# A change to a kernel

A Trainium2 kernel in Tile for eight cores. Each change is traced through the code before it is run; then its result is given, and at the end why.

## The inputs

From the reference program:

~~~python
kernel_name = 'mk_decoder_postln_d1_seqx_r8_4365b9'
~~~

The reference program's inputs, by name, type and shape, before any split over the cores:

~~~text
x: bfloat16 [8, 128, 128]
ctx_1024: bfloat16 [8, 77, 128]
L0_attn_w_qkv: bfloat16 [128, 3072]
L0_attn_w_conv: bfloat16 [16, 1, 13, 1]
L0_attn_w_fc: bfloat16 [1024, 128]
L0_attn_b_fc: bfloat16 [128]
L0_ffn_gate_w: bfloat16 [128, 8]
L0_ffn_w1: bfloat16 [8, 128, 512]
L0_ffn_b1: bfloat16 [8, 512]
L0_ffn_w2: bfloat16 [8, 512, 128]
L0_ffn_b2: bfloat16 [8, 128]
~~~

## The kernel

This version passes the check below.

~~~python
from concourse import mybir
import concourse.bass as bass
from concourse.libnrt import PhysicalAddress
from concourse.replica_groups import get_dma_mask_from_physical, logical_to_physical_core_id
F32 = mybir.dt.float32
F32R = mybir.dt.float32r
BF = mybir.dt.bfloat16
U32 = mybir.dt.uint32
ALU = mybir.AluOpType
ACTF = mybir.ActivationFunctionType
AX = mybir.AxisListType
PSUM = bass.MemoryType.PSUM
ET = mybir.EngineType
def input_shard_spec():
    ax = ("core_a", "core_b", "hbm")
    return {"x": (ax, None, None), "ctx_1024": (ax, None, None)}
def kernel(tc, ins, outs):
    nc = tc.nc
    with tc.tile_pool(name="sb", bufs=1) as sb, tc.tile_pool(name="pv", bufs=1, space=PSUM) as pvp, tc.tile_pool(
        name="ps", bufs=1, space=PSUM
    ) as psp:
        with tc.manual_schedule(engines={ET.PE, ET.DVE, ET.Activation, ET.Pool, ET.SP}):
            body(tc, nc, ins, outs, sb, pvp, psp)
def body(tc, nc, ins, outs, sb, pvp, psp):
    x = ins["x"].rearrange("o t d -> (o t) d")
    ctx = ins["ctx_1024"].rearrange("o t d -> (o t) d")
    wqkv = ins["L0_attn_w_qkv"]
    wconv = ins["L0_attn_w_conv"].rearrange("h a k b -> h (a k b)")
    wfc = ins["L0_attn_w_fc"]
    bfc = ins["L0_attn_b_fc"]
    gate = ins["L0_ffn_gate_w"]
    w1 = ins["L0_ffn_w1"]
    b1 = ins["L0_ffn_b1"]
    w2 = ins["L0_ffn_w2"]
    b2 = ins["L0_ffn_b2"]
    out = outs[0]
    V, S, G, T, Y = nc.vector, nc.scalar, nc.gpsimd, nc.tensor, nc.sync
    def st(shape, dt, name):
        return sb.tile(shape, dt, name=name)
    def ps(shape, name, slot):
        return psp.tile(shape, F32, name=name, tag=slot)
    def q32(k):
        return slice(32 * k, 32 * k + 32)
    def bc4(t):
        return t[:].rearrange("p (o j) -> p o j", o=1).to_broadcast([128, 4, 32])
    def free(later, earlier):
        tc.declare_no_dep(later.ins, earlier.ins, reason="both only read PSUM")
    def row3(ap):
        return ap.rearrange("p (n o) -> p n o", o=1)
    def last_bc(ap, n, k):
        return ap.rearrange("p (n o) -> p n o", o=1).to_broadcast([128, n, k])
    x_sb = st([128, 128], BF, "x_sb")
    Y.dma_start(out=x_sb[:], in_=x[:, :])
    wk = st([128, 1024], BF, "wk")
    S.dma_start(out=wk[:], in_=wqkv[:, 1024:2048])
    wq = st([128, 1024], BF, "wq")
    Y.dma_start(out=wq[:], in_=wqkv[:, 0:1024])
    wc_sb = st([16, 13], BF, "wc_sb")
    Y.dma_start(out=wc_sb[:], in_=wconv[:, :])
    wv = st([128, 1024], BF, "wv")
    Y.dma_start(out=wv[:], in_=wqkv[:, 2048:3072])
    wfc_sb = st([128, 8, 128], BF, "wfc_sb")
    Y.dma_start(out=wfc_sb[:], in_=wfc.rearrange("(c p) o -> p c o", p=128))
    ctx_sb = st([77, 128], BF, "ctx_sb")
    Y.dma_start(out=ctx_sb[:], in_=ctx[:, :])
    bfc_sb = st([128, 1], BF, "bfc_sb")
    Y.dma_start(out=bfc_sb[:], in_=bfc.rearrange("(d o) -> d o", o=1))
    b16 = st([128, 4], BF, "b16")
    Y.dma_start(out=b16[:], in_=b1[6].rearrange("(c p) -> p c", p=128))
    gate_sb = st([128, 8], BF, "gate_sb")
    Y.dma_start(out=gate_sb[:], in_=gate[:, :])
    b1_sb = st([128, 8, 128], BF, "b1_sb")
    b2_sb = st([128, 8, 128], BF, "b2_sb")
    eye3 = st([128, 288], BF, "eye3")
    klBD = st([128, 8, 2, 32], F32, "klBD")
    qlBD = st([128, 8, 128], F32R, "qlBD")
    uBD = st([128, 8, 128], F32R, "uBD")
    wtile = st([128, 512], BF, "wtile")
    V.memset(wtile[:], 0.0)
    def fill(p, *cols):
        for n in cols:
            T.matmul(p[:, 0:n], lhsT=wtile[:, 0:128], rhs=wtile[:, 0:n], start=True, stop=True)
    def warm(name, slot, *cols):
        fill(ps([128, 512], name, slot), *cols)
    G.memset(eye3[:], 0.0)
    G.affine_select(out=eye3[:, 0:128], in_=eye3[:, 0:128], compare_op=ALU.not_equal, fill=1.0, base=0,
                    pattern=[[-1, 128]], channel_multiplier=1)
    G.affine_select(out=eye3[:, 160:288], in_=eye3[:, 160:288], compare_op=ALU.not_equal, fill=1.0, base=-127,
                    pattern=[[1, 128]], channel_multiplier=1)
    V.memset(klBD[:], 0.0)
    V.reduce_max(out=eye3[:, 128:160], in_=eye3[:, 0:128].rearrange("p (m l) -> p m l", l=4), axis=AX.X)
    V.memset(qlBD[:].bitcast(F32), 0.0)
    idf = st([128, 128], F32, "idf")
    V.tensor_copy(idf[:], eye3[:, 0:128])
    iq = st([128, 32], F32, "iq")
    iq35 = st([128, 32], F32, "iq35")
    iq6 = st([128, 32], F32, "iq6")
    iq275 = st([128, 32], F32, "iq275")
    i35, i6875, i275 = bc4(iq35), bc4(iq6), bc4(iq275)
    bones = st([128, 4, 32], F32, "bones")
    qsum = st([128, 4], F32, "qsum")
    aTI = st([128, 4, 64], F32, "aTI")
    onesf = st([1, 128], F32, "onesf")
    def small_consts():
        V.reduce_sum(out=qsum[:], in_=idf[:].rearrange("p (a b) -> p a b", a=4), axis=AX.X)
        V.reduce_sum(out=iq[:], in_=idf[:].rearrange("p (a b) -> p b a", a=4), axis=AX.X)
        V.tensor_scalar(iq35[:], iq[:], -3.5, None, ALU.mult)
        V.tensor_scalar(iq6[:], iq[:], 0.6875, None, ALU.mult)
        V.tensor_scalar(iq275[:], iq[:], 2.75, None, ALU.mult)
        V.tensor_copy(aTI[:, :, 32:64], bc4(iq))
        V.memset(onesf[:], 1.0)
    G.memset(uBD[:].bitcast(F32), 0.0)
    zero = st([128, 1024], BF, "zero")
    G.memset(zero[:].bitcast(F32), 0.0)
    G.memset(b1_sb[:].bitcast(F32), 0.0)
    G.memset(b2_sb[:].bitcast(F32), 0.0)
    mhalf = st([128, 1], F32, "mhalf")
    G.memset(mhalf[:], -0.5)
    euler = st([128, 1], F32, "euler")
    G.memset(euler[:], 2.718281828459045)
    onesb = st([128, 128], BF, "onesb")
    G.memset(onesb[:], 0.0)
    G.memset(onesb[0:1, :], 1.0)
    wpad = st([16, 256], F32, "wpad")
    G.memset(wpad[:], 0.0)
    idr = st([128, 128], F32R, "idr")
    G.tensor_copy(idr[:], eye3[:, 0:128])
    wpad_d = nc.dram_tensor("wpad_d", [16, 256], F32)
    tmat = st([128, 16, 128], F32, "tmat")
    cproj = st([128, 128], BF, "cproj")
    ctxP = st([128, 128], BF, "ctxP")
    ctxTr = st([128, 128], F32R, "ctxTr")
    ctxc = st([128, 128], F32R, "ctxc")
    ind4 = st([128, 4, 128], BF, "ind4")
    EPSC = (128 * 1e-5) ** 0.5
    epsc = st([1, 1], F32, "epsc")
    c1 = st([128, 128], F32R, "c1")
    bfcb = st([128, 128], BF, "bfcb")
    def pool_consts():
        G.tensor_copy(wpad[:, 121:134], wc_sb[:, ::-1])
        G.tensor_scalar(wpad[:, 127:128], wpad[:, 127:128], 1.0, None, ALU.add)
        Y.dma_start(out=wpad_d[:, :], in_=wpad[:])
        Y.dma_start(out=b1_sb[0:4], in_=b1.rearrange("e (c f) -> c e f", c=4))
        Y.dma_start(out=b2_sb[0:1], in_=b2.rearrange("(o e) d -> o e d", o=1))
        G.tensor_copy(bones[:], last_bc(qsum[:], 4, 32))
        G.tensor_scalar(cproj[:], idf[:], -1.0 / 128, None, ALU.add)
        G.memset(ctxP[:], 0.0)
        G.memset(ctxTr[:].bitcast(F32), 0.0)
        G.memset(ctxc[:].bitcast(F32), 0.0)
        G.memset(epsc[:], EPSC)
    def banks(n, name, bank):
        return pvp.tile([128, n, 512], F32, name=name, tag=name, offset=2048 * bank)
    sim2 = banks(1, "sim2", 0)
    warm("warm0", "s3", 512, 512, 512, 512)
    xt_ps = ps([128, 288], "xt_ps", "s0")
    T.matmul(xt_ps[:], lhsT=x_sb[:], rhs=eye3[:], start=True, stop=True)
    warm("warm1", "s3", 512, 512)
    xlhi = st([128, 32], BF, "xlhi")
    V.tensor_copy(xlhi[:], xt_ps[:, 128:160])
    xllo = st([128, 32], BF, "xllo")
    V.tensor_tensor(xllo[:], xt_ps[:, 128:160], xlhi[:], op=ALU.subtract)
    small_consts()
    pool_consts()
    xt = st([128, 128], BF, "xt")
    S.copy(xt[:], xt_ps[:, 0:128])
    xtr = st([128, 128], BF, "xtr")
    S.copy(xtr[:], xt_ps[:, 160:288])
    kl_ps = ps([128, 8, 32], "kl_ps", "s1")
    ql_ps = [ps([128, 4, 32], "qla_ps", "s2"), ps([128, 4, 32], "qlb_ps", "s0")]
    def land_mm(p, w, cs):
        for k, c in enumerate(cs):
            T.matmul(p[:, k, :], lhsT=w[:, c * 128 : (c + 1) * 128], rhs=xlhi[:], start=True, stop=False)
            T.matmul(p[:, k, :], lhsT=w[:, c * 128 : (c + 1) * 128], rhs=xllo[:], start=False, stop=True)
    land_mm(kl_ps, wk, range(8))
    land_mm(ql_ps[0], wq, range(4))
    land_mm(ql_ps[1], wq, range(4, 8))
    ck0 = S.activation(klBD[0:64, :, 0, :], kl_ps[0:64], ACTF.Copy, scale=0.25)
    ck1 = V.tensor_scalar(klBD[64:128, :, 1, :], kl_ps[64:128], 0.25, None, ALU.mult)
    free(ck1, ck0)
    qlT = st([128, 8, 32], F32, "qlT")
    V.tensor_scalar(qlT[:, 0:4, :], ql_ps[0][:], 1.0 / 32, None, ALU.mult)
    S.activation(qlT[:, 4:8, :], ql_ps[1][:], ACTF.Copy, scale=1.0 / 32)
    kT = st([128, 8, 128], F32R, "kT")
    qT = st([128, 8, 128], F32R, "qT")
    v_sb = st([128, 1024], F32R, "v_sb")
    def proj_mm(name, w, rhs, hf, slot):
        p = ps([128, 4, 128], f"{name}{hf}", slot)
        for c in range(4):
            T.matmul(p[:, c, :], lhsT=w[:, (hf * 4 + c) * 128 : (hf * 4 + c + 1) * 128], rhs=rhs, start=True, stop=True)
        return p
    def v_mm(hf, slot):
        p = ps([128, 512], f"v{hf}", slot) if isinstance(slot, str) else slot
        T.matmul(p[:], lhsT=xt[:], rhs=wv[:, hf * 512 : hf * 512 + 512], start=True, stop=True)
        return p
    k0 = proj_mm("kT", wk, xt[:], 0, "s3")
    for c in range(8):
        T.matmul(sim2[q32(c % 4), 0, (c // 4) * 64 : (c // 4) * 64 + 64], lhsT=qlT[:, c, :],
                 rhs=klBD[:, c].rearrange("p e j -> p (e j)"), start=True, stop=True)
    s2 = sim2[:, 0, 0:128].rearrange("p (g j) -> p g j", j=32)
    mx2 = st([128, 4], F32, "mx2")
    V.tensor_reduce(mx2[:], s2, axis=AX.X, op=ALU.max)
    a_A = st([128, 4, 32], F32, "a_A")
    V.tensor_tensor(a_A[:], s2, last_bc(mx2[:], 4, 32), op=ALU.subtract)
    k1 = proj_mm("kT", wk, xt[:], 1, "s0")
    for e in range(2):
        dst = qlBD[64 * e : 64 * e + 64].rearrange("p (g b) (t e i) -> p g (b t) e i", b=2, t=2, e=2)[:, :, 0::3, e, :]
        S.copy(dst, qlT[64 * e : 64 * e + 64].rearrange("p (g b) i -> p g b i", b=2))
    S.copy(kT[:, 0:4, :], k0[:])
    S.activation(a_A[:], a_A[:], ACTF.Exp)
    S.copy(kT[:, 4:8, :], k1[:])
    al_ps = ps([128, 512], "al_ps", "s1")
    fill(al_ps, 512)
    p3 = ps([128, 4, 128], "sim3", "s2")
    def sim3_mm(lo, hi):
        for g in range(lo, hi):
            for b in range(2):
                T.matmul(p3[:, g, :], lhsT=qlBD[:, 2 * g + b, :], rhs=kT[:, 2 * g + b, :], start=b == 0, stop=b == 1)
    sim3_mm(0, 2)
    qp0 = proj_mm("qT", wq, xtr[:], 0, "s3")
    S.copy(qT[:, 0:4, :], qp0[:])
    kl8 = st([128, 8, 64], F32R, "kl8")
    G.tensor_scalar(kl8[:], klBD[:].rearrange("p c e j -> p c (e j)"), 0.125, None, ALU.mult)
    sm2 = st([128, 4], F32, "sm2")
    V.reduce_sum(out=sm2[:], in_=a_A[:], axis=AX.X)
    V.reciprocal(sm2[:], sm2[:])
    an = st([128, 4, 32], F32, "an")
    V.tensor_tensor(an[:], a_A[:], last_bc(sm2[:], 4, 32), op=ALU.mult)
    sim3_mm(2, 4)
    T.matmul(al_ps[:, 0:128], lhsT=bones[:].rearrange("p r j -> p (r j)"), rhs=an[:].rearrange("p g j -> p (g j)"),
             start=True, stop=True)
    V.transpose(aTI[:, :, 0:32], an[:])
    mine = st([128, 1], F32, "mine")
    V.reduce_max(out=mine[:], in_=al_ps[:, 0:128], axis=AX.X)
    every = st([1, 32], F32, "every")
    with tc.collective(replica_groups=[list(range(8))], shared_outs=[every[:]], sems=1) as cc:
        (recv,) = cc.sems
        inc = cc.remote_dma_broadcast_einops(every[:], mine[0:128:32, :], remote_sem=recv, repeat="R p f -> S f (R p)")
        cc.wait_inc(recv, inc, acquire=[every[:]])
    grid = [(r, g) for r in range(4) for g in range(4)]
    ss = banks(4, "ss", 0)
    for r, g in grid:
        T.matmul(ss[q32(g), r, 64:128], lhsT=aTI[q32(r), g, 0:32], rhs=aTI[q32(r), g, :], start=True, stop=True)
    p1 = ps([128, 16, 32], "sim1", "s3")
    def sim1_mm(lo, hi):
        for c in range(lo, hi):
            T.matmul(p1[:, 2 * c : 2 * c + 2, :].rearrange("p e j -> p (e j)"), lhsT=qT[:, c, :], rhs=kl8[:, c, :],
                     start=True, stop=True)
    sim1_mm(0, 4)
    ba_ps = ps([128, 4, 32], "ba_ps", "s0")
    for g, r in grid:
        T.matmul(ba_ps[q32(r), g, :], lhsT=aTI[q32(r), g, 0:32], rhs=aTI[q32(r), g, 0:32], start=True, stop=True)
    X = st([128, 4, 64], F32, "X0")
    S.copy(X[:], ss[:, :, 64:128])
    r0 = [banks(2, "r0a", 0), banks(2, "r0b", 2)]
    for g, r in grid:
        T.matmul(r0[g // 2][q32(r), g % 2, 0:64], lhsT=X[q32(g), r, 0:32], rhs=X[q32(g), r, :], start=True, stop=True)
    nm3 = st([128, 4], F32, "nm3")
    sm3 = st([128, 4], F32, "sm3")
    a3 = st([128, 4, 128], F32, "a3")
    V.tensor_reduce(nm3[:], p3[:], axis=AX.X, op=ALU.max, negate=True)
    XA = st([128, 4, 64], F32, "XA")
    V.tensor_scalar(XA[:, :, 32:64], an[:], -3.5, None, ALU.mult)
    V.tensor_scalar(XA[:, :, 0:32], ba_ps[:], -3.5, None, ALU.mult)
    mx1 = st([128, 16], F32, "mx1")
    V.reduce_max(out=mx1[:, 0:8], in_=p1[:, 0:8, :], axis=AX.X)
    c2 = st([128, 128], F32R, "c2")
    iota8 = st([128, 8], F32, "iota8")
    gatef = st([128, 8], F32, "gatef")
    b16f = st([128, 4], F32, "b16f")
    wfs = st([128, 8], F32, "wfs")
    wtr = st([128, 8, 64], F32, "wtr")
    G.memset(ind4[:].bitcast(F32), 0.0)
    G.affine_select(out=ind4[:], in_=ind4[:], compare_op=ALU.not_equal, fill=1.0, base=0,
                    pattern=[[-1, 4], [0, 128]], channel_multiplier=1)
    G.iota(iota8[:], pattern=[[1, 8]], base=0, channel_multiplier=0, allow_small_or_imprecise_dtypes=True)
    G.tensor_copy(gatef[:], gate_sb[:])
    G.tensor_copy(b16f[:], b16[:])
    def wtr_half(n):
        G.tensor_tensor(wtr[:, :, 0:n], wtr[:, :, 0:n], wtr[:, :, n : 2 * n], op=ALU.add)
    w1_sb = st([128, 8, 512], BF, "w1_sb")
    w2_sb = st([128, 8, 4, 128], BF, "w2_sb")
    G.tensor_copy(tmat[0:1, :, 0:1], row3(every[:, 0:16]))
    Y.dma_start(out=tmat[:], in_=bass.AP(wpad_d, 0, [[1, 128], [256, 16], [1, 128]]))
    G.tensor_copy(w1_sb[0:1, :, 0:1], row3(every[:, 0:8]))
    G.tensor_copy(w2_sb[0:1, :, 0, 0:1], row3(every[:, 0:8]))
    for hf in range(2):
        e4 = slice(hf * 4, hf * 4 + 4)
        Y.dma_start(out=w1_sb[:, e4, :], in_=w1[e4].rearrange("e d f -> d e f"))
        Y.dma_start(out=w2_sb[:, e4], in_=w2[e4].rearrange("e (c f) o -> f e c o", c=4))
    land = nc.dram_tensor("land", [1024, 128], BF)
    G.tensor_tensor(zero[0:1, 0:1], zero[0:1, 0:1], every[:, 0:1], op=ALU.mult)
    Y.dma_start(out=land[:, :].rearrange("(p a) d -> p (a d)", p=128), in_=zero[:])
    G.tensor_copy(bfcb[:], bfc_sb[:].to_broadcast([128, 128]))
    G.tensor_tensor(wtr[:], wfc_sb[:, :, 0:64], wfc_sb[:, :, 64:128], op=ALU.add)
    for n in (32, 16, 8, 4, 2):
        wtr_half(n)
    G.tensor_tensor(row3(wfs[:]), wtr[:, :, 0:1], wtr[:, :, 1:2], op=ALU.add)
    G.tensor_scalar(wfs[:], wfs[:], 1.0 / 128, None, ALU.mult)
    def a3_exp(g):
        S.activation(a3[:, g, :], p3[:, g, :], ACTF.Exp, bias=nm3[:, g : g + 1], accum_out=sm3[:, g : g + 1])
    a3_exp(0)
    a3_exp(1)
    T.matmul(al_ps[:, 128:160], lhsT=onesf[:], rhs=every[:], start=True, stop=True)
    qp1 = proj_mm("qT", wq, xtr[:], 1, "s0")
    sc = st([128, 4], F32, "sc")
    mx, al, na4, a84 = (sc[:, k : k + 1] for k in range(4))
    V.reduce_max(out=mx, in_=al_ps[:, 128:160], axis=AX.X)
    V.reciprocal(al, mx)
    fill(al_ps, 512, 512)
    a3_exp(2)
    a3_exp(3)
    Y84 = st([128, 4, 32], F32, "Y84")
    P84 = st([128, 4, 32], F32, "P84")
    S.activation(a84, al, ACTF.Copy, scale=0.84375)
    S.activation(Y84[:], X[:, :, 0:32], ACTF.Copy, scale=a84)
    S.copy(qT[:, 4:8, :], qp1[:])
    S.activation(P84[:], X[:, :, 32:64], ACTF.Copy, scale=0.84375)
    hold = {}
    a1 = st([128, 16, 32], F32, "a1")
    a3r = st([128, 4, 128], F32R, "a3r")
    a3t = st([128, 4, 128], F32R, "a3t")
    sm1 = st([128, 16], F32, "sm1")
    a1n = st([128, 16, 32], F32, "a1n")
    A = st([128, 4, 128], F32R, "A")
    wff = st([128, 8, 128], F32R, "wff")
    f_B = st([128, 4, 128], F32, "f_B")
    def a3t_mm(lo, hi):
        for g in range(lo, hi):
            T.matmul(hold["a3t"][:, g * 128 : g * 128 + 128], lhsT=a3r[:, g, :], rhs=idr[:], start=True, stop=True)
    def u_mm(lo, hi):
        if lo == 0:
            hold["u"] = ps([128, 8, 64], "u_ps", "s1")
        for c in range(lo, hi):
            T.matmul(hold["u"][:, c, :], lhsT=v_sb[:, c * 128 : (c + 1) * 128],
                     rhs=a3t[:, c // 2, (c % 2) * 64 : (c % 2) * 64 + 64], start=True, stop=True)
    def f_mm(lo, hi):
        if lo == 0:
            hold["f"] = ps([128, 4, 128], "pf", "s2")
        for r in range(lo, hi):
            for b in range(2):
                T.matmul(hold["f"][:, r, :], lhsT=uBD[:, r + 4 * b, :], rhs=wff[:, r + 4 * b, :], start=b == 0, stop=b == 1)
    def at_mm(lo, hi):
        for g in range(lo, hi):
            for r in range(4):
                c, e = 4 * (g // 2) + r, g % 2
                T.matmul(hold["at3" if g == 3 else "at"][q32(r), g * 128 : g * 128 + 128], lhsT=a1n[:, 2 * c + e, :], rhs=tmat[:, 2 * c + e, :],
                         start=True, stop=True)
    def consts(k):
        if k == 0:
            cx_ps = hold["cx"] = hold["w"]
            T.matmul(cx_ps[:, 0:77], lhsT=ctx_sb[:], rhs=eye3[0:77, 0:77], start=True, stop=True)
            S.copy(ctxP[:, 0:77], cx_ps[:, 0:77])
            G.tensor_copy(ctxTr[:, 0:77], ctxP[:, 0:77])
        elif k == 1:
            T.matmul(hold["cx"][0:77, 128:256], lhsT=ctxP[:, 0:77], rhs=cproj[:], start=True, stop=True)
        else:
            S.copy(ctxc[0:77, :], hold["cx"][0:77, 128:256])
    def c1_init():
        c1_ps = hold["c1"]
        T.matmul(c1_ps[:, 0:128], lhsT=xt[:], rhs=cproj[:], start=True, stop=False)
        T.matmul(c1_ps[:, 0:128], lhsT=bfcb[:], rhs=cproj[:], start=False, stop=False)
    def u_evac():
        prev = None
        for b in range(2):
            for e in range(2):
                t = 2 * b + e
                cur = (V.tensor_copy if e else S.copy)(uBD[64 * e : 64 * e + 64, 4 * b : 4 * b + 4, 32 * t : 32 * t + 32],
                                                       hold["u"][64 * e : 64 * e + 64, 4 * b : 4 * b + 4, 32 * e : 32 * e + 32])
                if prev is not None:
                    free(cur, prev)
                prev = cur
    def gapA(it):
        if it == 1:
            hold["v1"] = v_mm(1, "s1")
            fill(hold["a3t"], 512)
        elif it == 2:
            c1_init()
            hold["at"] = ps([128, 512], "at_ps", "s3")
            fill(hold["at"], 512, 512)
        elif it == 3:
            u_mm(5, 8)
            fill(hold["at"], 512)
        elif it == 4:
            at_mm(2, 3)
            f_mm(0, 1)
        elif it == 5:
            f_mm(2, 4)
    def gapB(it):
        if it == 0:
            hold["v0"] = v_mm(0, "s0")
            sim1_mm(4, 8)
            hold["a3t"] = ps([128, 512], "a3t_ps", "s2")
            fill(hold["a3t"], 512)
        elif it == 1:
            a3t_mm(0, 4)
            hold["c1"] = ps([128, 129], "c1_ps", "s0")
            T.matmul(hold["c1"][:, 128:129], lhsT=onesf[:], rhs=epsc[:], start=True, stop=True)
        elif it == 2:
            u_mm(0, 5)
            fill(hold["at"], 512)
        elif it == 3:
            at_mm(0, 2)
        elif it == 4:
            f_mm(1, 2)
        elif it == 5:
            hold["at3"] = ps([128, 512], "at3_ps", "s1")
            at_mm(3, 4)
            S.copy(A[:, 3, :], hold["at3"][:, 384:512])
            hold["w"] = ps([128, 512], "warm2", "s2")
    def sideS2(it):
        if it == 0:
            V.tensor_scalar(na4, al, -0.25, None, ALU.mult)
            V.reciprocal(sm3[:], sm3[:])
            V.tensor_tensor(hold["Gh0"][:], Y84[:], i35, op=ALU.add)
            for g in range(4):
                S.activation(a3r[:, g, :], a3[:, g, :], ACTF.Copy, scale=sm3[:, g : g + 1])
            G.tensor_tensor(wff[:], wfc_sb[:], last_bc(wfs[:], 8, 128), op=ALU.subtract)
        elif it == 1:
            S.copy(v_sb[:, 512:1024], hold["v1"][:])
            V.tensor_tensor(a1[:], p1[:], last_bc(mx1[:], 16, 32), op=ALU.subtract)
            S.activation(a1[:], a1[:], ACTF.Exp)
        elif it == 2:
            V.reduce_sum(out=sm1[:], in_=a1[:], axis=AX.X)
        elif it == 3:
            u_evac()
        elif it == 4:
            S.preload_act_table(ACTF.Gelu_apprx_tanh)
        elif it == 5:
            S.activation(f_B[:], hold["f"][:], ACTF.Copy, scale=al)
            S.copy(A[:, 0:3, :], hold["at"][:, 0:384].rearrange("p (g t) -> p g t", g=3))
    def sideS1(it):
        if it == 1:
            S.copy(v_sb[:, 0:512], hold["v0"][:])
            V.reduce_max(out=mx1[:, 8:16], in_=p1[:, 8:16, :], axis=AX.X)
        elif it == 2:
            S.copy(a3t[:], hold["a3t"][:].rearrange("p (g t) -> p g t", g=4))
        elif it == 3:
            V.reciprocal(sm1[:], sm1[:])
            G.tensor_tensor(a1n[:], a1[:], last_bc(sm1[:], 16, 32), op=ALU.mult)
    Gm = None
    for it in range(6):
        last = it == 5
        D = st([128, 4, 32], F32, f"D{it % 2}")
        Tn = st([128, 4, 64], F32, f"Tn{it % 2}")
        Xn = st([128, 4, 64], F32, f"X{(it + 1) % 2}")
        Gn = st([128, 4, 32], F32, f"G{(it + 1) % 2}")
        Gh = st([128, 4, 32], F32, f"Gh{it % 2}")
        lo = 32 if last else 0
        if it == 0:
            hold["Gh0"] = Gh
            for k in range(2):
                V.scalar_tensor_tensor(Tn[:, 2 * k : 2 * k + 2], r0[k][:, :, 0:64], al, XA[:, 2 * k : 2 * k + 2],
                                       op0=ALU.mult, op1=ALU.add)
            for k in range(2):
                V.scalar_tensor_tensor(D[:, 2 * k : 2 * k + 2], Tn[:, 2 * k : 2 * k + 2, 0:32], al, i275[:, 0:2],
                                       op0=ALU.mult, op1=ALU.add)
        else:
            s1 = [banks(2, f"s1a{it}", 0), banks(2, f"s1b{it}", 2)]
            for g, r in grid:
                T.matmul(s1[g // 2][q32(r), g % 2, 0:64], lhsT=Gm[q32(g), r, :], rhs=X[q32(g), r, :], start=True, stop=True)
            if not last:
                V.scalar_tensor_tensor(Gh[:], X[:, :, 0:32], 0.84375, i35, op0=ALU.mult, op1=ALU.add)
            sideS1(it)
            gapA(it)
            for k in range(2):
                V.scalar_tensor_tensor(D[:, 2 * k : 2 * k + 2], s1[k][:, :, 0:32], 0.25, i6875[:, 0:2], op0=ALU.mult,
                                       op1=ALU.add)
            S.copy(Tn[:, 0:2, lo:64], s1[0][:, :, lo:64])
            V.tensor_copy(Tn[:, 2:4, lo:64], s1[1][:, :, lo:64])
        s2 = banks(4, f"s2_{it}", 0)
        for g in range(4):
            for r in range(4):
                T.matmul(s2[q32(g), r, 128 + lo : 192], lhsT=D[q32(r), g, :], rhs=Tn[q32(r), g, lo:64], start=True, stop=True)
        sideS2(it)
        gapB(it)
        if it == 0:
            V.scalar_tensor_tensor(Gn[:], s2[:, :, 128:160], na4, Gh[:], op0=ALU.mult, op1=ALU.add)
            V.scalar_tensor_tensor(Xn[:, :, 0:32], s2[:, :, 128:160], na4, Y84[:], op0=ALU.mult, op1=ALU.add)
            V.scalar_tensor_tensor(Xn[:, :, 32:64], s2[:, :, 160:192], -0.25, P84[:], op0=ALU.mult, op1=ALU.add)
        else:
            if not last:
                V.tensor_tensor(Gn[:], Gh[:], s2[:, :, 128:160], op=ALU.subtract)
            V.scalar_tensor_tensor(Xn[:, :, lo:64], X[:, :, lo:64], 0.84375, s2[:, :, 128 + lo : 192], op0=ALU.mult,
                                   op1=ALU.subtract)
        X, Gm = Xn, Gn
    XP = X
    zf_ps = [banks(2, "zfa", 0), banks(2, "zfb", 2)]
    for g, r in grid:
        T.matmul(zf_ps[g // 2][q32(r), g % 2, 0:128], lhsT=XP[q32(g), r, 32:64], rhs=f_B[q32(g), r, :], start=True, stop=True)
    ZF = st([128, 4, 128], F32R, "ZF")
    for k in range(2):
        V.tensor_copy(ZF[:, k, :], zf_ps[0][:, k, 0:128])
        S.copy(ZF[:, 2 + k, :], zf_ps[1][:, k, 0:128])
    fill(hold["w"], 512)
    consts(0)
    c1_ps = hold["c1"]
    for g in (0, 2, 1, 3):
        T.matmul(c1_ps[:, 0:128], lhsT=A[:, g, :], rhs=ZF[:, g, :], start=False, stop=g == 3)
    ybk = [banks(1, f"y{hf}", hf)[:, 0, :] for hf in range(2)]
    yps = {e: ybk[e % 2][:, e // 2 * 128 : e // 2 * 128 + 128] for e in range(4)}
    hps = {}
    def y_bank(hf):
        T.matmul(ybk[hf][:, 0:256].rearrange("p (e d) -> p e d", e=2), lhsT=onesb[:], rhs=b2_sb[:, hf:4:2, :], start=True,
                 stop=True)
    def h_bank(e, ap):
        hps[e] = ap
    def b1_pre(e):
        T.matmul(hps[e].rearrange("p (c t) -> p c t", c=4), lhsT=b1_sb[:, e, :], rhs=ind4[:], start=True, stop=False)
    h_bank(0, banks(1, "hp0", 2)[:, 0, :])
    h_bank(1, banks(1, "hp1", 3)[:, 0, :])
    junk = st([128, 129], F32, "junk")
    ms = st([128, 1], F32, "ms")
    S.activation(junk[:], c1_ps[:], ACTF.Square, scale=128 ** -0.5, accum_out=ms[:])
    consts(1)
    consts(2)
    V.tensor_copy(c1[:], c1_ps[:, 0:128])
    rs1 = st([128, 1], F32, "rs1")
    G.tensor_tensor(rs1[:], ms[:], mhalf[:], op=ALU.pow)
    fill(ybk[0], 512)
    y_bank(0)
    fill(ybk[1], 512)
    fill(hps[0], 512)
    b1_pre(0)
    dg1 = st([128, 128], F32R, "dg1")
    V.tensor_scalar(dg1[:], idf[:], rs1[:], None, ALU.mult)
    r2_ps = ps([128, 129], "r2_ps", "s2")
    r2t_ps = ps([128, 128], "r2t_ps", "s0")
    T.matmul(r2t_ps[:], lhsT=c1[:], rhs=dg1[:], start=True, stop=True)
    x1T = st([128, 128], F32R, "x1T")
    V.tensor_copy(x1T[:], r2t_ps[:])
    T.matmul(r2_ps[:, 128:129], lhsT=onesf[:], rhs=epsc[:], start=True, stop=True)
    T.matmul(r2_ps[:, 0:128], lhsT=dg1[:], rhs=c1[:], start=True, stop=False)
    hT_ps = ps([128, 128], "hT_ps", "s3")
    T.matmul(hT_ps[:], lhsT=ctxTr[:], rhs=x1T[:], start=True, stop=True)
    ga = st([128, 128], F32R, "ga")
    S.activation(ga[:], hT_ps[:], ACTF.Gelu_apprx_tanh)
    fill(hps[1], 512)
    T.matmul(r2_ps[:, 0:128], lhsT=ga[:], rhs=ctxc[:], start=False, stop=True)
    T.matmul(r2t_ps[:], lhsT=ctxc[:], rhs=ga[:], start=False, stop=True, skip_group_check=True)
    for e, ap in ((2, lambda: ps([128, 512], "hp2", "s1")[:]), (4, lambda: ps([128, 512], "hp4", "s3")[:])):
        h_bank(e, ap())
    for e in (1, 2, 4):
        b1_pre(e)
    def ln_stats(src, tag):
        bst = st([128, 6], F32, "bst" + tag)
        V.bn_stats(out=bst[:], in_=src)
        bag = st([128, 2], F32, "bag" + tag)
        V.bn_aggr(out=bag[:], in_=bst[:])
        rs = st([128, 1], F32, "rs" + tag)
        V.tensor_scalar(bag[:, 1:2], bag[:, 1:2], 1e-5, None, ALU.add)
        G.tensor_tensor(rs[:], bag[:, 1:2], mhalf[:], op=ALU.pow)
        return bag, rs
    ms2 = st([128, 1], F32, "ms2")
    S.activation(junk[:], r2_ps[:], ACTF.Square, scale=128 ** -0.5, accum_out=ms2[:])
    S.preload_act_table(ACTF.Gelu)
    V.tensor_copy(c2[:], r2_ps[:, 0:128])
    rs2 = st([128, 1], F32, "rs2")
    G.tensor_tensor(rs2[:], ms2[:], mhalf[:], op=ALU.pow)
    c2T = st([128, 128], F32, "c2T")
    V.tensor_copy(c2T[:], r2t_ps[:])
    dg2 = st([128, 128], F32R, "dg2")
    V.tensor_scalar(dg2[:], idf[:], rs2[:], None, ALU.mult)
    lg_ps = ps([128, 8], "lg_ps", "s0")
    T.matmul(lg_ps[:], lhsT=c2T[:], rhs=gatef[:], start=True, stop=True)
    lg = st([128, 8], F32, "lg")
    V.tensor_copy(lg[:], lg_ps[:])
    mx8 = st([128, 8], F32, "mx8")
    V.max(out=mx8[:], in_=lg[:])
    h_bank(5, ps([128, 512], "hp5", "s2")[:])
    b1_pre(5)
    x2t_ps = ybk[1][:, 256:384]
    T.matmul(x2t_ps, lhsT=c2[:], rhs=dg2[:], start=True, stop=True)
    x2T = st([128, 128], BF, "x2T")
    V.tensor_copy(x2T[:], x2t_ps)
    h_bank(3, ps([128, 512], "hp3", "s0")[:])
    b1_pre(3)
    ix8 = st([128, 8], U32, "ix8")
    ld = st([128, 8], F32, "ld")
    V.tensor_scalar(ld[:], lg[:], mx8[:, 0:1], rs2[:], ALU.subtract, ALU.mult)
    V.max_index(out=ix8[:], in_max=mx8[:], in_values=lg[:])
    x2 = st([128, 128], F32, "x2")
    V.tensor_scalar(x2[:], c2[:].bitcast(F32), rs2[:], None, ALU.mult)
    ixf = st([128, 1], F32, "ixf")
    V.tensor_copy(ixf[:], ix8[:, 0:1])
    ee = st([128, 8], F32, "ee")
    es = st([128, 1], F32, "es")
    ew = st([128, 1], F32, "ew")
    gt = st([128, 8], F32, "gt")
    S.activation(ee[:], ld[:], ACTF.Tanh, scale=-0.5)
    V.tensor_scalar(ee[:], ee[:], 1.0, None, ALU.add)
    V.reciprocal(ee[:], ee[:])
    V.reduce_sum(out=es[:], in_=ee[:], axis=AX.X)
    V.tensor_scalar(es[:], es[:], 2.0, -8.0, ALU.mult, ALU.add)
    V.reciprocal(ew[:], es[:])
    V.tensor_scalar(gt[:], iota8[:], ixf[:], ew[:], ALU.is_equal, ALU.mult)
    he = {}
    def w1_mm(e):
        for c in range(4):
            T.matmul(hps[e][:, c * 128 : c * 128 + 128], lhsT=w1_sb[:, e, c * 128 : (c + 1) * 128], rhs=x2T[:], start=e == 6,
                     stop=e == 6 or c == 3)
        he[e] = sb.tile([128, 4, 128], BF, name=f"he{e}")
        pre = hps[e].rearrange("p (c t) -> p c t", c=4)
        if e == 6:
            hb = st([128, 4, 128], F32, "hb")
            V.tensor_tensor(hb[:], pre, last_bc(b16f[:], 4, 128), op=ALU.add)
            pre = hb[:]
        S.activation(he[e][:], pre, ACTF.Gelu)
    acc = [x2, None]
    def w2_mm(e):
        y = yps[e]
        for c in range(4):
            T.matmul(y, lhsT=he[e][:, c, :], rhs=w2_sb[:, e, c, :], start=False, stop=c == 3, skip_group_check=True)
        nacc = st([128, 128], F32, f"acc{e}")
        k = e % 2
        if acc[k] is None:
            V.tensor_scalar(nacc[:], y, gt[:, e : e + 1], None, ALU.mult)
        else:
            V.scalar_tensor_tensor(nacc[:], y, gt[:, e : e + 1], acc[k][:], op0=ALU.mult, op1=ALU.add)
        acc[k] = nacc
    for e in range(4):
        w1_mm(e)
        if e == 3:
            y_bank(1)
    for e in range(4, 8):
        if e >= 6:
            h_bank(e, banks(1, f"hp{e}", e - 4)[:, 0, :])
        if e == 7:
            b1_pre(e)
        w1_mm(e)
        if e in (5, 6):
            w2_mm(e - 5)
    w2_mm(2)
    w2_mm(3)
    for e, slot in ((4, "s1"), (5, "s0"), (6, "s3"), (7, "s2")):
        yps[e] = ps([128, 128], f"y{e}", slot)[:]
        T.matmul(yps[e], lhsT=onesb[:], rhs=b2_sb[:, e, :], start=True, stop=True)
        w2_mm(e)
    r3 = st([128, 128], F32, "r3")
    V.tensor_tensor(r3[:], acc[0][:], acc[1][:], op=ALU.add)
    bag3, rs3 = ln_stats(r3[:], "3")
    o = st([128, 128], BF, "o")
    V.tensor_scalar(o[:], r3[:], bag3[:, 0:1], rs3[:], ALU.subtract, ALU.mult)
    with tc.collective(replica_groups=[list(range(8))], shared_outs=[land[:, :]], sems=1) as cc:
        (recv,) = cc.sems
        for arm in tc.SwitchCoreId([ET.Pool]):
            rank = arm.logical % 8
            base = arm.logical - rank
            phys = [logical_to_physical_core_id(base + q, arm.node_id_4) for q in range(8)]
            pa = PhysicalAddress.from_phys(phys[0], node_id=arm.node_id_4)
            masks = [get_dma_mask_from_physical(phys[q], phys[0]) for q in range(8)]
            cc.remote_dma(land[rank * 128 : rank * 128 + 128, :], o[:], remote_sem=recv, pid=pa.pnc, routing_id=pa.rid,
                          dma_engine_mask=masks[rank])
            if rank == 0:
                cc.wait_inc(recv, sum(m.bit_count() for m in masks), acquire=[land[:, :]])
    Y.dma_start(out=out.rearrange("r p f -> (r p) f"), in_=land[:, :])
~~~

## The check

Each version is built for the chip and then run in the instruction-level simulator with its race detector on. The run must end, and the outputs must be finite and agree with the reference within bounds. A version can fail by a data race, a semaphore race, a deadlock, NaN or inf, wrong values, a read of memory that it has not written, or a refusal by the build. The simulator fills memory that was never written with NaN and refuses most reads of bytes that still belong to an earlier tile. Tile gives a tile its slot at its first write; tiles of one tag take their slots in the order in which the code first writes them, while other ready work may be reordered; a deadlock over slots is found when the kernel is built. The race detector takes semaphore waits and drains, with what follows from them, as order. Queue order serves between TensorE's matmuls and transposes, except in the row-tile case below; on another engine it does not order a compute instruction's write after an earlier compute instruction's read, whatever the distance. It also counts as data races, when nothing orders them, two engines on one PSUM bank and 32-partition quadrant, reads included; two matmuls from different row tiles of one tiling mode into one bank and quadrant; and two Pool instructions in which different Q7 cores both read or both write the same 16 partitions, the cores being counted from each operand's start partition. A wait on an engine's compute instruction covers its earlier compute instructions. Most reads of SBUF or PSUM bytes last written under another tensor's name are refused, padding included.

## Change 1, to the kernel above

~~~diff
--- before.py
+++ after.py
@@ -463,10 +463,9 @@
             sideS1(it)
             gapA(it)
             for k in range(2):
-                V.scalar_tensor_tensor(D[:, 2 * k : 2 * k + 2], s1[k][:, :, 0:32], 0.25, i6875[:, 0:2], op0=ALU.mult,
-                                       op1=ALU.add)
-            S.copy(Tn[:, 0:2, lo:64], s1[0][:, :, lo:64])
-            V.tensor_copy(Tn[:, 2:4, lo:64], s1[1][:, :, lo:64])
+                dk = V.scalar_tensor_tensor(D[:, 2 * k : 2 * k + 2], s1[k][:, :, 0:32], 0.25, i6875[:, 0:2], op0=ALU.mult,
+                                            op1=ALU.add)
+                free(S.copy(Tn[:, 2 * k : 2 * k + 2, lo:64], s1[k][:, :, lo:64]), dk)
         s2 = banks(4, f"s2_{it}", 0)
         for g in range(4):
             for r in range(4):
~~~

### Trace

1. The diff has one hunk, in the `else` branch of the six-trip loop (trips 1 to 5).
   - The two `V.scalar_tensor_tensor` calls that write `D` keep their operands; each result is now named `dk`.
   - `S.copy(Tn[:, 0:2, lo:64], s1[0]...)` moves inside the loop as its k=0 case.
   - `V.tensor_copy(Tn[:, 2:4, lo:64], s1[1]...)` goes; the k=1 case becomes an `S.copy`.
   - Each `S.copy` is passed to `free(..., dk)`.
   - Touched: `D{it % 2}`, `Tn{it % 2}`, PSUM banks 0-1 (`s1a`) and 2-3 (`s1b`).

2. Are the names and operands sound? `free(later, earlier)` calls `tc.declare_no_dep(later.ins, earlier.ins, ...)`. `u_evac` already passes results of `S.copy` and `V.tensor_copy` to it, so both kinds of result carry `.ins`. The copy is fp32 PSUM to fp32 SBUF, [128, 2, 64], or [128, 2, 32] on trip 5 where `lo` is 32. ScalarE may read PSUM, and the old k=0 copy had this same form. The operands are legal.

3. Is `Tn` fully written before it is read? On trip 1 k=0 writes groups 0:2 and k=1 writes 2:4, columns 0:64. The `s2` matmuls read `Tn[q32(r), g, lo:64]`, g from 0 to 3. On trip 5 columns 32:64 are both written and read. PE's waits follow the tile dependencies, now on ScalarE for both halves, and the no-dep declaration does not name the matmuls. Coverage is complete.

4. Do slots hold? `Tn1` is first written on trip 1 and again on trips 3 and 5; `Tn0` on trips 0, 2 and 4. A reuse waits for the `s2` matmuls two trips earlier, which finished before the present `X` and `Gm` could exist. No slot cycle arises.

5. What did the removed dependency order? Take trip 1, k=0. The STT reads `s1[0][:, :, 0:32]`: banks 0 and 1, all 128 partitions, on VectorE. The copy reads `s1[0][:, :, 0:64]`: the same banks and partitions, on ScalarE. Before the change nothing was declared free here, so Tile's same-bank serialization made the ScalarE copy wait for the VectorE read; the second half stayed on VectorE with its own STT. Now `free` drops the edge for both pairs.

6. Does another path restore the order? ScalarE's copy needs PE's `s1a` matmuls and the `Tn1` slot. Its queue predecessor on trip 1 is `S.copy(v_sb[:, 0:512], hold["v0"][:])` in `sideS1`, which needs PE only. VectorE's STT needs the same `s1a` matmuls, and follows `Gh` and, on trip 1, the `mx1` reduce on its queue. Neither gives ScalarE a wait on `D`. `D` and `Tn` are separate tensors, so no SBUF dependency joins them. The first join is at the `s2` matmuls, after both reads. The pair is unordered.

7. Trip 3 gives the same picture: `sideS1(3)` issues only a VectorE reciprocal and a Pool multiply, and `gapA(3)` issues PE work. On trip 5 the STT reads columns 0:32 and the copy 32:64. The bytes are disjoint, yet the banks and quadrants are shared. The k=1 pair meets likewise on banks 2 and 3; the k=0 copy ahead of it waits on no `D` write.

8. Is the helper's reason, "both only read PSUM", enough? The Trainium skill's PSUM page says that ScalarE and VectorE reading one bank and 32-partition quadrant at once raise `PSUM_COLLISION`, reads against reads included, even at disjoint columns. The check counts that as a data race. The earlier uses of `free` differ: `ck0` takes partitions 0:64 and `ck1` takes 64:128, and in `u_evac` consecutive evacuations alternate between `64 * e` halves. Those pairs sit in different quadrants. Here each pair covers all four quadrants of both its banks.

9. Could wrong values or a hang come earlier? The arithmetic is unchanged, and every PE wait on `D` and `Tn` remains, so no hang or unwritten read precedes. The one fault is the unordered VectorE and ScalarE access to banks 0-1, first met on trip 1 and repeated on every later trip and in banks 2-3. Both instructions become ready from the same matmuls. The race detector is expected to report a PSUM bank conflict.

Verdict before the run: it fails with a data race (chance of passing: 4 in 100).

### Result

The version failed with a data race.

~~~text
concourse.bass_interp.WorkerRaceCondition: Worker process crashed during simulation: 1 (exit code 1), 2 (exit code 1), 3 (exit code 1), 4 (exit code 1), 5 (exit code 1), 6 (exit code 1), 7 (exit code 1), 8 (exit code 1)
Worker 1 raised bass_rust.PsumBankConflict: PSUM bank conflict (core 0): DVE READ(s1a1_500) and the earlier Activation READ(s1a1_500) both use PSUM bank 0, partitions 0-31, and nothing orders them: the earlier instruction is Activation instruction #26 and engine DVE is only synchronized with Activation instructions through #20. Two engines may not access one 2048-byte PSUM bank within the same 32-partition quadrant at the same time, reads included and whether or not their bytes overlap (here partitions 0-127 on Activation and 0-127 on DVE): the bank is one single-ported RAM per partition and t [cut]
Prior Instruction I-525 : ACT TensorCopy wait:S[PE_88]>=158 out=[dt.float32@Tn1_496_set:[[256, 128], [1, 128]]] in=[dt.float32@s1a1_500_set:[[1024, 128], [512, 2], [1, 64]]]  update:S[Activation_88]++1 layer=timed_kernel
Current Instruction I-524 : DVE TensorScalarPtr wait:S[PE_88]>=158 out=[dt.float32@D1_495_set:[[128, 128], [1, 64]]] in=[dt.float32@s1a1_500_set:[[1024, 128], [512, 2], [1, 32]], 0.25, dt.float32@iq6_147_set:[[32, 128], [0, 2], [1, 32]]] op0=AluOpType.mult reverse0=False op1=AluOpType.add reverse1=False apply_transpose=False is_tensor_scalar_addr=False is_scalar_tensor_tensor=True is_tensor_tensor_scan=False negate_second_output=False  update:S[DVE_88]++1 layer=timed_kernel
Prior Instruction Traceback:
File "kernel.py", line 23, in kernel
body(tc, nc, ins, outs, sb, pvp,
~~~

## Trying a fix

Steps 5, 6 and 8 found this fault: ACT I-525 (`Tn1_496`) and DVE I-524 (`D1_495`) both read `s1a1_500` in bank 0 after only `PE_88>=158`. The repair must restore the VectorE-to-ScalarE dependency that `free` removes for both halves, keeping both copies on ScalarE.

~~~diff
--- before.py
+++ after.py
@@ -464,7 +464,7 @@
             gapA(it)
             for k in range(2):
-                dk = V.scalar_tensor_tensor(D[:, 2 * k : 2 * k + 2], s1[k][:, :, 0:32], 0.25, i6875[:, 0:2], op0=ALU.mult,
-                                            op1=ALU.add)
-                free(S.copy(Tn[:, 2 * k : 2 * k + 2, lo:64], s1[k][:, :, lo:64]), dk)
+                V.scalar_tensor_tensor(D[:, 2 * k : 2 * k + 2], s1[k][:, :, 0:32], 0.25, i6875[:, 0:2], op0=ALU.mult,
+                                       op1=ALU.add)
+                S.copy(Tn[:, 2 * k : 2 * k + 2, lo:64], s1[k][:, :, lo:64])
         s2 = banks(4, f"s2_{it}", 0)
         for g in range(4):
~~~

Without the declaration, Tile makes each ScalarE copy wait for the VectorE read of its own bank pair, on trips 1 to 5. The k=0 copy may overlap the k=1 VectorE read, but those use banks 0-1 and 2-3. No tile or slot is added, and the waits run forward from VectorE to ScalarE, so a cycle is unlikely. The remaining risk is a hidden conflict elsewhere; the tracked `Tn` reuse should cover its change of writer. Chance of passing: 95 in 100.

The patched version passed the check.

The run confirms that the race is gone with both `Tn` halves still copied by ScalarE; the patched version was not run on a chip. The patch cures the fault: it gives up only the declared overlap of each copy with the `D` read of its own bank pair. The k=0 and k=1 orders were not tested apart. Dropping the name `dk` is tidying, and no other printed use of `free` needs mending.

## Why change 1 failed

The rule stands on the Trainium skill's PSUM page: two engines may not touch one bank and 32-partition quadrant at once, reads included. Before the change, Tile's same-bank dependency ordered the `s1[0]` copy after its `D` read, and the `s1[1]` copy shared VectorE with its own.

On a chip the two reads could collide too: the PSUM page measured VectorE-read against ScalarE-read colliding, with `PSUM_COLLISION`, status 1004 and mostly wrong data. This kernel on a chip: not run.

The trace in hindsight. The forecast was right. Steps 6 and 8 decided it, and they hold: nothing gives ScalarE a wait on `D`, and the older uses of `free` keep to different quadrants. The result settles that the detector does count two reads. The failing run stopped at trip 1, so it did not show step 7's later trips or the pair on banks 2-3; the patched version ran through them with the order in place. No second fault appeared, and no step rested on left-out lines.

To carry over. When a change declares two PSUM reads on different engines independent, check that they sit in different banks or different 32-partition quadrants, or that another wait still orders them; being reads, or having disjoint columns, does not make them safe.
